# A change to a kernel

A Trainium2 kernel in raw Bass. Each change is traced through the code before it is run; then its result is given, and at the end why.

## The inputs

From the reference program:

~~~python
kernel_name = 'mk_flamingo_gated_d1_seqx_r8_f01f62'
~~~

The reference program's inputs, by name, type and shape:

~~~text
x: float32 [4, 256, 256]
fside_BxS2xS2_0: float32 [4, 256, 256]
ctx_1024: float32 [4, 256, 128]
g_xattn: float32 [1]
g_ffn: float32 [1]
L0_ffn_expert_wealth: float32 [8]
L0_ffn_conf_W: float32 [8, 256]
L0_ffn_conf_b: float32 [8]
L0_ffn_base_gate: float32 [256, 896]
L0_ffn_base_up: float32 [256, 896]
L0_ffn_base_down: float32 [896, 256]
L0_ffn_gate_A: float32 [8, 256, 64]
L0_ffn_gate_B: float32 [8, 64, 896]
L0_ffn_up_A: float32 [8, 256, 64]
L0_ffn_up_B: float32 [8, 64, 896]
L0_ffn_down_A: float32 [8, 896, 64]
L0_ffn_down_B: float32 [8, 64, 256]
~~~

## The kernel

This version passes the check below. Parts that the changes do not touch are left out, as marked.

~~~python
from contextlib import ExitStack
import concourse.bass as bass
from concourse import mybir
ALU = mybir.AluOpType
ACT = mybir.ActivationFunctionType
F32 = mybir.dt.float32
F32R = mybir.dt.float32r
I32 = mybir.dt.int32
U32 = mybir.dt.uint32
BF16 = mybir.dt.bfloat16
AX_X = mybir.AxisListType.X
P = 128
# ... lines 13 to 16 left out
BIG = 3.0e38
GE = 2
def pair_tiles(pairs, groups):
    return (pairs + groups * (P - 1)) // P
def products_of(m):
    def split_product(outs, hi, lo, whi, wlo, first, last):
        n = len(outs)
        for i in range(n):
            m.matmul(outs[i], hi, whi[i], start=first, stop=False, skip_group_check=True)
        for i in range(n):
            m.matmul(outs[i], hi, wlo[i], start=False, stop=False, skip_group_check=True)
        for i in range(n):
            ins = m.matmul(outs[i], lo, whi[i], start=False, stop=last, skip_group_check=True)
        return ins
    return split_product
def build(nc, x, fside, ctxw, g_xattn, g_ffn, wealth, conf_W, conf_b,
          base_gate, base_up, base_down, gate_A, gate_B, up_A, up_B, down_A, down_B, xn, gun, yg, out):
    NB, S, H = x.shape
    I2 = ctxw.shape[2]
    E, _, R = gate_A.shape
    I = base_gate.shape[1]
    ER = E * R
    SCALING = 16.0 / 64.0
    TB = S // P
    NT = NB * TB
    HC, EC, IC = H // P, ER // P, I // P
    IH = I // 2
    K = 2
    NG = K * NT
    PAIRS = NG * P
    G = E // GE
    GR = GE * R
    PT = pair_tiles(PAIRS, G)
# ... lines 50 to 53 left out
    with stack:
        def sem(name):
            return stack.enter_context(nc.semaphore(name))
        def sb(name, shape, dt=F32, scope=stack):
            return scope.enter_context(nc.sbuf_tensor(name, shape, dt))
        def ps(name, shape, dt=F32, scope=stack):
            return scope.enter_context(nc.psum_tensor(name, shape, dt))
        xs_all = sb("x_resid", [P, NT, H])
        ident = sb("ident", [P, P])
        identb = sb("identb", [P, P], BF16)
        stage1 = ExitStack()
# ... lines 65 to 71 stand in the diff
        WBg_lo = sb("WBg_lo", [P, G, I], F32R)
        WB_hi, WB_lo = (WBg_hi, WBu_hi), (WBg_lo, WBu_lo)
        WA_hi = sb("WA_hi", [P, HC, 2, G, GR], F32R)
        WA_lo = sb("WA_lo", [P, HC, 2, G, GR], F32R)
        WdA_hi = sb("WdA_hi", [P, IC, G, GR], F32R)
        WdA_lo = sb("WdA_lo", [P, IC, G, GR], F32R)
# ... lines 78 to 81 left out
        gid = sb("gid", [1, PT], I32)
        dest = sb("dest", [P, PT], I32)
        tok = sb("tok", [P, PT], I32)
        mask = sb("mask", [P, PT, GE])
# ... lines 86 to 92 left out
        with part1:
            def s1(name, shape, dt=F32):
                return sb(name, shape, dt, part1)
# ... lines 96 to 116 left out
            spread2 = s1("spread2", [P, NT])
            rstd2 = s1("rstd2", [P, NT])
            cW = s1("cW", [E, H])
            cWT_hi = s1("cWT_hi", [P, HC, E], F32R)
            cWT_lo = s1("cWT_lo", [P, HC, E], F32R)
            rows = s1("rows", [P, 2, E])
# ... lines 123 to 132 stand in the diff
            onesb = s1("onesb", [P, P], BF16)
            place = s1("place", [P, NG, G])
            placef = s1("placef", [P, NG])
# ... lines 136 to 143 stand in the diff
            fcol = s1("fcol", [P, P])
# ... lines 145 to 157 stand in the diff
            with linear:
                qT = sb("qT", [P, NB, 2, HC, S], BF16, linear)
            linear = ExitStack()
            with linear:
                atrow = sb("atrow", [P, NG, P], BF16, linear)
            sb("qT_rows", [P, NB, 2, HC, S], BF16, part1)
            x2T_hi = s1("x2T_hi", [P, NB, HC, S], F32R)
            x2T_lo = s1("x2T_lo", [P, NB, HC, S], F32R)
# ... lines 166 to 194 left out
        with psum:
            A = [ps(f"bank{i}", [P, 512], F32, psum) for i in range(8)]
# ... lines 197 to 202 left out
            pX = ps("pX", [P, 512], F32, psum)
        d_c, d_small = sem("d_c"), sem("d_small")
        d_x, d_w = [sem(f"d_x{b}") for b in range(NB)], [sem(f"d_w{b}") for b in range(NB)]
        d_xn = sem("d_xn")
# ... lines 207 to 217 left out
        s_t2, s_t2T, s_q2T, s_mm2, s_cbc, s_crow = sem("s_t2"), sem("s_t2T"), sem("s_q2T"), sem("s_mm2"), sem("s_cbc"), sem("s_crow")
        s_deq2, s_x1 = sem("s_deq2"), sem("s_x1")
        s_bg, s_bu, s_bgc, s_buc = sem("s_bg"), sem("s_bu"), sem("s_bgc"), sem("s_buc")
# ... lines 221 to 227 stand in the diff
        s_before0 = sem("s_before0")
        s_pickb, s_rank, s_atrow, s_attrib, s_sorted, s_plan = (sem("s_pickb"), sem("s_rank"), sem("s_atrow"), sem("s_attrib"),
                                                               sem("s_sorted"), sem("s_plan"))
        d_xin, d_y = sem("d_xin"), sem("d_y")
        d_bin = [sem("d_bin0"), sem("d_bin1")]
        s_gadd, s_uadd = sem("s_gadd"), sem("s_uadd")
        s_direct = sem("s_direct")
        s_xT, s_xhi, s_xlo = sem("s_xT"), sem("s_xhi"), sem("s_xlo")
        s_A, s_xac, s_xaT, s_xahi, s_xalo = sem("s_A"), sem("s_xac"), sem("s_xaT"), sem("s_xahi"), sem("s_xalo")
# ... lines 237 to 247 left out
        def add(moves, hi, lo, width):
# ... lines 249 to 270 left out
        CH_U = len(chunks)
# ... lines 272 to 274 left out
        CH_1 = len(chunks)
# ... lines 276 to 281 left out
        NCH = len(chunks)
# ... lines 283 to 285 left out
        PRE = NT - 2
# ... lines 287 to 293 left out
        def beta(b):
            return A[2 * b + 1]
# ... lines 296 to 303 left out
        def _(sp):
# ... lines 305 to 319 left out
            for b in range(NB):
                sp.wait_ge(s_sum[b], 1)
                sp.dma_start(ov[b], xs_all[:, TB * b:TB * (b + 1), :]).then_inc(d_out, 16)
            sp.wait_ge(d_out, 16 * NB)
        @block.gpsimd
        def _(pool):
            g = nc.gpsimd
            g.memset(ident[:, :], 0.0).then_inc(s_zero, 1)
            g.memset(ones[:, :], 1.0).then_inc(s_ones, 1)
            pool.wait_ge(s_zero, 1)
            g.affine_select(out=ident[:, :], in_=ident[:, :], compare_op=ALU.not_equal, fill=1.0, base=0,
                            pattern=[[-1, P]], channel_multiplier=1).then_inc(s_ident, 1)
            pool.wait_ge(s_ident, 1)
            g.tensor_copy(identb[:, :], ident[:, :]).then_inc(s_identb, 1)
            g.memset(before[:, :], 1.0).then_inc(s_before0, 1)
            pool.wait_ge(s_before0, 1)
            g.affine_select(out=before[:, :], in_=before[:, :], compare_op=ALU.is_ge, fill=0.0, base=-1,
                            pattern=[[1, P]], channel_multiplier=-1).then_inc(s_before, 1)
# ... lines 338 to 345 left out
            for i, value in enumerate((-0.5, 0.5)):
                g.memset(half[:, i, :], value).then_inc(s_half, 1)
            for e in range(E):
# ... lines 349 to 355 stand in the diff
                if n >= CH_1:
                    src = src.rearrange("p (c h) -> p c h", h=H)
                pool.wait_ge(s_whi, n + 1)
                g.tensor_tensor(lo, src, hi, ALU.subtract).then_inc(s_wlo, 1)
            lo_done = [0]
            def lo(count):
                for _ in range(count):
                    split_lo(lo_done[0])
                    lo_done[0] += 1
            def deviations(b, wide, made, root, rooted):
                ts = slice(TB * b, TB * (b + 1))
                pool.wait_ge(made, b + 1)
                g.tensor_tensor(root[:, ts], wide[:, ts], half[:, 0, 0:TB], ALU.pow).then_inc(rooted, 1)
# ... lines 369 to 372 left out
            def roots1(b):
                pool.wait_ge(s_ratio, b + 1)
                g.tensor_tensor(s_rs[:, b], tmp8[:, b, :].unsqueeze(1).to_broadcast([P, 2, HC]), half[:, :, :], ALU.pow).then_inc(s_srs, 1)
            def gated(b):
                pool.wait_ge(s_sg, b + 1)
                hq = dequantised(b)
                g.tensor_tensor(q2[:, b, 0:2, :], hq[:, :, 0:I2], hq[:, :, I2:2 * I2], ALU.mult).then_inc(s_a, 1)
            def roots2(b):
                pool.wait_ge(s_ratio2, b + 1)
                g.tensor_tensor(s_rs2[:, b], tmp4[:, b:b + 1].to_broadcast([P, 2]), half[:, :, 0], ALU.pow).then_inc(s_srs2, 1)
# ... lines 383 to 406 left out
            lo(1)
            gated(3)
            deviations2(1)
            lo(1)
            roots2(3)
            lo(4)
# ... lines 413 to 419 stand in the diff
                g.indirect_dma_start(out=xin[:, :], out_offset=None, in_=xn,
                                     in_offset=bass.IndirectOffsetOnAxis(ap=tok[:, j:j + 1], axis=0)).then_inc(d_xin, 16)
            def gather_base(j):
# ... lines 423 to 425 left out
                g.indirect_dma_start(out=bin_[:, j % 2].rearrange("p a i -> p (a i)"), out_offset=None, in_=gun,
                                     in_offset=bass.IndirectOffsetOnAxis(ap=tok[:, j:j + 1], axis=0)).then_inc(d_bin[j % 2], 16)
            def scatter(j):
                pool.wait_ge(s_yc, j + 1)
                g.indirect_dma_start(out=yg, out_offset=bass.IndirectOffsetOnAxis(ap=dest[:, j:j + 1], axis=0),
# ... lines 431 to 453 stand in the diff
                bt = slice(TB * b, TB * (b + 1))
                g.tensor_tensor(xs_all[:, bt, :], xs_all[:, bt, :], yr[:, 1, bt, :], ALU.add).then_inc(s_sum[b], 1)
        @block.scalar
        def _(act):
# ... lines 458 to 461 left out
            a.dma_start(cW[:, :], conf_W).then_inc(d_small, 16)
            a.dma_start(rows[:, 0, :], conf_b.rearrange("(a e) -> a e", a=1).to_broadcast([P, E])).then_inc(d_small, 16)
            a.dma_start(rows[:, 1, :], wealth.rearrange("(a e) -> a e", a=1).to_broadcast([P, E])).then_inc(d_small, 16)
            a.dma_start(gin[:, 0:1], g_xattn.rearrange("(a e) -> a e", a=1).to_broadcast([P, 1])).then_inc(d_small, 16)
            a.dma_start(gin[:, 1:2], g_ffn.rearrange("(a e) -> a e", a=1).to_broadcast([P, 1])).then_inc(d_small, 16)
            def split(count, end=CH_1):
                for _ in range(count):
# ... lines 469 to 471 left out
                    _, hi, _, width = chunks[n]
                    src = raw[:, n % RING, 0:width]
                    if n >= CH_1:
# ... lines 475 to 481 stand in the diff
            done = [0]
            def rows_scaled(b):
# ... lines 484 to 495 left out
            def integers_w(b):
                act.wait_ge(s_twT, b + 1)
                a.activation(qT[:, b, 1].rearrange("p c s -> p (c s)"), beta(b)[:, :], ACT.Identity, bias=rounder[:, 1:2]).then_inc(s_qw, 1)
            def scales_w(b):
                act.wait_ge(s_wbc, b + 1)
                a.copy(row_scales(b), beta(b)[:, 0:S]).then_inc(s_wrow, 1)
# ... lines 502 to 513 left out
            def scales_c(b):
                act.wait_ge(s_cbc, b + 1)
                a.copy(row_scales(b), alpha(b)[:, 0:S]).then_inc(s_crow, 1)
            def x2_hi(b):
# ... lines 518 to 526 stand in the diff
                base_store(t)
            def base_half(t, gu):
                made, copied = ((s_bg, s_bgc), (s_bu, s_buc))[gu]
                act.wait_ge(made, t + 1)
                if t >= 2 and gu == 0:
                    act.wait_ge(d_bn[t % 2], 16 * (t // 2))
                a.copy(brow[:, t % 2, gu].rearrange("p (a i) -> p a i", a=2), base_bank(t, gu)[:, :, 0:IH]).then_inc(copied, 1)
            def base_store(t):
                act.wait_ge(s_bgc, t + 1)
                act.wait_ge(s_buc, t + 1)
                a.dma_start(gun[t * P:(t + 1) * P, :], brow[:, t % 2].rearrange("p a i -> p (a i)")).then_inc(d_bn[t % 2], 16)
# ... lines 538 to 550 left out
            act.wait_ge(d_small, 80)
# ... lines 552 to 575 left out
            split(1)
            scales_w(3)
            x2_hi(0)
# ... lines 579 to 585 stand in the diff
            integers2(2)
            split(1)
# ... lines 588 to 594 stand in the diff
            base_half(1, 0)
            scales_c(3)
            split(1)
            base_half(1, 1)
            base_store(1)
# ... lines 600 to 624 stand in the diff
            split(2)
            base_half(5, 0)
# ... lines 627 to 638 stand in the diff
                    act.wait_ge(s_A, j)
                if isinstance(j, int) and j == 1:
                    act.wait_ge(s_direct, 1)
                a.copy(xT_hi[:, :, :].rearrange("p c q -> p (c q)"), pX[:, 0:H]).then_inc(s_xhi, 1)
            def xa_hi(j, first=False):
                act.wait_ge(s_xaT, j + 1)
                if not first:
                    act.wait_ge(s_u, j)
                a.copy(xaT_hi[:, :, :].rearrange("p a q -> p (a q)"), pX[:, H:H + 2 * P]).then_inc(s_xahi, 1)
            def group(j):
                src = gid[0:1, j:j + 1] if isinstance(j, int) else gid[0:1, bass.ds(j, 1)]
                return act.value_load(src, min_val=0, max_val=G - 1)
            def down_A_group(j, i, g):
                if isinstance(j, int) and j == 0:
                    act.wait_ge(s_wlo, CH_DA)
                else:
                    act.wait_ge(s_down, j)
                to, w = ((Wd_hi, WdA_hi), (Wd_lo, WdA_lo))[i]
                a.copy(to[:, :, H:H + GR], w[:, :, bass.ds(g, 1), :].rearrange("p c a r -> p c (a r)")).then_inc(s_Wd, 1)
            def silu(j):
                act.wait_ge(s_gadd, j + 1)
                a.activation(gb[:, :], gb[:, :], ACT.Silu).then_inc(s_silu, 1)
            def h_hi(j, first=False):
                act.wait_ge(s_hT, j + 1)
                if not first:
                    act.wait_ge(s_down, j)
                a.copy(hT_hi[:, :, :].rearrange("p c q -> p (c q)"),
                       pT[:, :, :].rearrange("p a q -> p (a q)")[:, 0:I]).then_inc(s_hhi, 1)
            def z_hi(j, first=False):
# ... lines 668 to 670 left out
                a.copy(zT_hi[:, :], pX[:, 0:P]).then_inc(s_zhi, 1)
            def tile(j, back2=True, back3=True, last=False):
# ... lines 673 to 676 left out
                down_A_group(j - 1, 0, g)
                down_A_group(j - 1, 1, g)
                if not last:
                    x_hi(j + 1)
# ... lines 681 to 696 stand in the diff
            tile(PT - 1, last=True)
            g = group(PT - 1)
            h_hi(PT - 1)
            z_hi(PT - 2)
            down_A_group(PT - 1, 0, g)
# ... lines 702 to 709 left out
        def _(dve):
# ... lines 711 to 713 left out
            def link(ins):
                ins.then_inc(s_chain, 1)
                chains[0] += 1
                dve.wait_ge(s_chain, chains[0])
# ... lines 718 to 793 left out
            def smooth2(b):
# ... lines 795 to 797 left out
                v.tensor_tensor(q2v, q2v, beta(b)[:, 0:2 * I2].rearrange("p (w q) -> p w q", w=2).unsqueeze(2).to_broadcast([P, 2, 2, I2]),
                                ALU.mult).then_inc(s_smooth2, 1)
# ... lines 800 to 806 left out
                v.tensor_scalar(sc2g[:, b, :], am[:, 0:TB], EPS, step[:, :], ALU.max, ALU.mult).then_inc(s_sc2g, 1)
# ... lines 808 to 815 left out
            def residual(b):
                dve.wait_ge(s_deq2, b + 1)
                xv_ = xs_all[:, 2 * b:2 * b + 2, :]
                v.tensor_tensor(xv_, xv_, dequantised(b), ALU.add).then_inc(s_x1, 1)
            def x2_lo(b):
# ... lines 821 to 831 stand in the diff
            stats1(1)
            normal1(0)
# ... lines 834 to 867 left out
            residual(1)
            dequantise1(3)
# ... lines 870 to 879 stand in the diff
            dequantise2(3)
            normal2(2)
            residual(3)
# ... lines 883 to 934 stand in the diff
            v.tensor_tensor(atrow[:, :, :], prow[:, :].unsqueeze(2).to_broadcast([P, NG, P]),
# ... lines 936 to 961 stand in the diff
            dve.wait_ge(s_share, 3)
            dve.wait_ge(d_xn, 16 * NB)
            def x_lo(j):
                dve.wait_ge(s_xhi, j + 1)
                v.tensor_tensor(xT_lo[:, :, :].rearrange("p c q -> p (c q)"), pX[:, 0:H],
                                xT_hi[:, :, :].rearrange("p c q -> p (c q)"), ALU.subtract).then_inc(s_xlo, 1)
# ... lines 968 to 972 left out
            def xa_mask(j, first=False):
                dve.wait_ge(s_A, j + 1)
                if not first:
                    dve.wait_ge(s_xaT, j)
                v.tensor_tensor(xa[:, :, :, :], pX[:, H:2 * H].rearrange("p (a e r) -> p a e r", a=2, e=GE), mask_of(j, 2),
                                ALU.mult).then_inc(s_xac, 1)
            def z_mask(j, first=False):
                dve.wait_ge(s_down, j + 1)
                if not first:
                    dve.wait_ge(s_zT, j)
                v.tensor_tensor(zb[:, :, :], pY[:, H:H + GR].rearrange("p (e r) -> p e r", e=GE), mask_of(j, 1),
                                ALU.mult).then_inc(s_zc, 1)
            def xa_lo(j):
                dve.wait_ge(s_xahi, j + 1)
                v.tensor_tensor(xaT_lo[:, :, :].rearrange("p a q -> p (a q)"), pX[:, H:H + 2 * P],
                                xaT_hi[:, :, :].rearrange("p a q -> p (a q)"), ALU.subtract).then_inc(s_xalo, 1)
            def halves(ap):
                return ap.rearrange("p (a i) -> p a i", a=2)
            def g_add(j, slot, first=False):
                dve.wait_ge(s_g, j + 1)
                if first:
                    v.tensor_copy(halves(gb[:, :]), pG[:, :, 0:IH]).then_inc(s_gadd, 1)
                    return
                dve.wait_ge(d_bin[slot], 8 * j + (0, 8)[slot])
                dve.wait_ge(s_h, j)
                v.tensor_tensor(halves(gb[:, :]), pG[:, :, 0:IH], halves(bin_[:, slot, 0, :]), ALU.add).then_inc(s_gadd, 1)
            def u_add(j, slot, first=False):
                dve.wait_ge(s_u, j + 1)
                if first:
                    v.tensor_copy(halves(hbuf[:, :]), pU[:, :, 0:IH]).then_inc(s_uadd, 1)
                    return
                dve.wait_ge(s_hT, j)
                v.tensor_tensor(halves(hbuf[:, :]), pU[:, :, 0:IH], halves(bin_[:, slot, 1, :]), ALU.add).then_inc(s_uadd, 1)
            def h_mul(j):
                dve.wait_ge(s_silu, j + 1)
                dve.wait_ge(s_uadd, j + 1)
                v.tensor_tensor(hbuf[:, :], hbuf[:, :], gb[:, :], ALU.mult).then_inc(s_h, 1)
            def h_lo(j):
                dve.wait_ge(s_hhi, j + 1)
                v.tensor_tensor(hT_lo[:, :, :].rearrange("p c q -> p (c q)"),
                                pT[:, :, :].rearrange("p a q -> p (a q)")[:, 0:I],
                                hT_hi[:, :, :].rearrange("p c q -> p (c q)"), ALU.subtract).then_inc(s_hlo, 1)
# ... lines 1015 to 1040 left out
            x_lo(1)
            for i in range(2):
                dve.wait_ge(d_bn[i], 16 * NT // 2)
            g_add(0, 0, True)
            xa_mask(1)
# ... lines 1046 to 1052 stand in the diff
                tile(j, 0)
                tile(j + 1, 1)
            tile(PT - 1, (PT - 1) % 2, last=True)
            z_lo(PT - 2)
            h_lo(PT - 1)
# ... lines 1058 to 1061 left out
            for b in range(NB):
                dve.wait_ge(d_rows[b][0], 16)
                for t in range(TB * b, TB * (b + 1)):
                    v.scalar_tensor_tensor(out=xs_all[:, t, :], in0=yr[:, 0, t, :], scalar=share[:, 0, t:t + 1],
                                           in1=xs_all[:, t, :], op0=ALU.mult, op1=ALU.add).then_inc(s_out1, 1)
# ... lines 1067 to 1074 left out
        def _(pe):
# ... lines 1076 to 1154 left out
            def logit_weights_T():
                pe.wait_ge(d_small, 80)
                pe.wait_ge(s_deq2, 1)
                for c in range(HC):
                    ins = m.transpose(beta(0)[:, c * E:(c + 1) * E], cW[:, c * P:(c + 1) * P], ident[0:E, 0:E])
                ins.then_inc(s_cWTp, 1)
            split_product = products_of(m)
            def logits(b):
                pe.wait_ge(s_x2lo, b + 1)
# ... lines 1164 to 1172 stand in the diff
                                     [Wbase_hi[:, gu, c, i * IH:(i + 1) * IH] for i in range(2)],
                                     [Wbase_lo[:, gu, c, i * IH:(i + 1) * IH] for i in range(2)], c == 0, last)
            def base_half(t, gu):
# ... lines 1176 to 1182 stand in the diff
                        pe.wait_ge(s_buc, t)
                elif gu == 0:
                    if t == TB:
                        pe.wait_ge(s_buc, t)
# ... lines 1187 to 1193 stand in the diff
                for c in range(HC):
                    if t == 0:
                        pe.wait_ge(s_wlo, 2 * (gu * HC + c + 1))
                    ins = base_product(base_bank(t, gu), gu, c, x2T_hi[:, b, c, q], x2T_lo[:, b, c, q], c == HC - 1)
                ins.then_inc(made, 1)
            def base(t):
                base_half(t, 0)
                base_half(t, 1)
# ... lines 1202 to 1261 left out
            base_half(1, 1)
            x2_T(2)
            base_half(2, 0)
            logits(2)
# ... lines 1266 to 1277 stand in the diff
            pe.wait_ge(s_before, 2)
            pe.wait_ge(s_onesb, 1)
            CNT = NG * G
            pf = pickb[:, :, :].rearrange("p g e -> p (g e)")
            m.matmul(A[7][:, 0:CNT], beforeb[:, :], pf, start=True, stop=True)
            for d in range(1, NG):
                m.matmul(A[7][:, d * G:CNT], onesb[:, :], pf[:, 0:CNT - d * G], start=False, stop=True, skip_group_check=True)
            for g in range(NG):
# ... lines 1286 to 1302 stand in the diff
            def x_T(j):
                pe.wait_ge(d_xin, 16 * (j + 1))
                for c in range(HC):
                    ins = m.transpose(pX[:, c * P:(c + 1) * P], xin[:, c * P:(c + 1) * P], ident[:, :])
                ins.then_inc(s_xT, 1)
            def project_A(j, e):
                pe.wait_ge(s_xlo, j + 1)
                for c in range(HC):
                    wsl = [w[:, c, :, bass.ds(e, 1), :].rearrange("p a g r -> p a (g r)") for w in (WA_hi, WA_lo)]
                    ins = split_product([pX[:, H:2 * H].rearrange("p (a r) -> p a r", a=2)], xT_hi[:, c, :], xT_lo[:, c, :],
                                        [wsl[0]], [wsl[1]], c == 0, c == HC - 1)
                ins.then_inc(s_A, 1)
            def xa_T(j):
                pe.wait_ge(s_xac, j + 1)
                for gu in range(2):
                    ins = m.transpose(pX[:, H + gu * P:H + (gu + 1) * P], xa[:, gu].rearrange("p e r -> p (e r)"), ident[:, :])
                ins.then_inc(s_xaT, 1)
            def expand_B(j, gu, halves_, e, first=False):
                if halves_[0] == 0:
                    if gu == 0:
                        pe.wait_ge(s_xalo, j + 1)
# ... lines 1324 to 1333 left out
            def h_T(j, first=False):
                pe.wait_ge(s_h, j + 1)
                if not first:
                    pe.wait_ge(s_hlo, j)
                for c in range(IC):
                    ins = m.transpose(pT[:, c // 4, (c % 4) * P:(c % 4 + 1) * P], hbuf[:, c * P:(c + 1) * P], ident[:, :])
                ins.then_inc(s_hT, 1)
            def down_products(j, chunks_, first=False):
# ... lines 1342 to 1357 left out
            def down_B_products(j, e):
                pe.wait_ge(s_zlo, j + 1)
                wsl = [w[:, bass.ds(e, 1), :].rearrange("p a w -> p (a w)") for w in (WdB_hi, WdB_lo)]
                split_product([pY[:, 0:H]], zT_hi[:, :], zT_lo[:, :], [wsl[0]], [wsl[1]], False, True).then_inc(s_y, 1)
            def tile(j, back2=True, last=False):
# ... lines 1363 to 1379 left out
                down_products(j - 1, range(IC - 1, IC), not back2)
                h_T(j)
            def direct(gu):
                pe.wait_ge((s_bgc, s_buc)[gu], NT)
                for c in range(HC):
# ... lines 1385 to 1404 stand in the diff
                tile(j)
                tile(j + 1)
            tile(PT - 1, last=True)
            z_T(PT - 2)
            down_B_products(PT - 2, group(PT - 2))
# ... lines 1410 to 1429 left out
    for name, rows, cols in (("normed", tokens, shape[2]), ("base_products", tokens, 2 * inputs['L0_ffn_base_gate'].shape[1]),
                             ("results", pairs + 128 * tiles, shape[2])):
# ... lines 1432 to 1436 left out
~~~

## The check

Each version is built for the chip and then run in the instruction-level simulator with its race detector on. The run must end, and the outputs must be finite and agree with the reference within bounds. A version can fail by a data race, a semaphore race, a deadlock, NaN or inf, wrong values, a read of memory that it has not written, or a refusal by the build. The simulator fills memory that was never written with NaN and refuses most reads of bytes that still belong to an earlier tile.

## Change 1, to the kernel above

~~~diff
--- before.py
+++ after.py
@@ -65,7 +65,6 @@
         with stage1:
             q1 = sb("q1", [P, 4, NB, H], F32, stage1)
             q2 = sb("q2", [P, NB, 4, I2], F32, stage1)
-            confT = sb("confT", [E, NB, S], F32, stage1)
         WBu_hi = sb("WBu_hi", [P, G, I], F32R)
         WBu_lo = sb("WBu_lo", [P, G, I], F32R)
         WBg_hi = sb("WBg_hi", [P, G, I], F32R)
@@ -123,10 +122,10 @@
             gin = s1("gin", [P, 2])
             rounder = s1("rounder", [P, 2])
             bids = s1("bids", [P, NT, E])
-            eq = s1("eq", [P, NT, E])
             pick = s1("pick", [P, K, NT, E])
             pickb = s1("pickb", [P, NG, G], BF16)
-            gp = s1("gp", [P, NG, G])
+            code = s1("code", [P, NG])
+            gnum = s1("gnum", [P, NG])
             par = s1("par", [P, NG])
             before = s1("before", [P, P])
             beforeb = s1("beforeb", [P, P], BF16)
@@ -136,8 +135,6 @@
             ptile = s1("ptile", [P, NG])
             prow = s1("prow", [P, NG])
             csum = s1("csum", [P, 3, 2 * G])
-            tiles_g = s1("tiles_g", [P, G])
-            start_g = s1("start_g", [P, G])
             icol = s1("icol", [P, P], I32)
             irow = s1("irow", [P, 1], I32)
             ipad = s1("ipad", [P, PT], I32)
@@ -145,13 +142,14 @@
             frow = s1("frow", [P, 1])
             fpad = s1("fpad", [P, PT])
             attile = s1("attile", [P, NG, PT])
-            attrib = s1("attrib", [P, NG, 4, PT], BF16)
-            sorted_ = s1("sorted", [P, 4, PT])
+            attrib = s1("attrib", [P, NG, 2, PT], BF16)
+            sorted_ = s1("sorted", [P, 2, PT])
+            second_e = s1("second_e", [P, PT])
+            empty = s1("empty", [P, PT])
             destf = s1("destf", [P, PT])
             past = s1("past", [1, PT, G])
             gidf = s1("gidf", [1, PT])
             best = s1("best", [P, 2, NT])
-            key = s1("key", [P, NT])
             tiebreak = s1("tiebreak", [P, E])
             dif = s1("dif", [P, NT])
             linear = ExitStack()
@@ -221,7 +219,7 @@
         d_bn = [sem("d_bn0"), sem("d_bn1")]
         s_var2, s_rstd2, s_x2 = sem("s_var2"), sem("s_rstd2"), sem("s_x2")
         s_x2Tp, s_x2hi, s_x2lo, s_cWTp, s_cWT = sem("s_x2Tp"), sem("s_x2hi"), sem("s_x2lo"), sem("s_cWTp"), sem("s_cWT")
-        s_confT, s_confTc, s_conf = sem("s_confT"), sem("s_confTc"), sem("s_conf")
+        s_confT, s_gid = sem("s_confT"), sem("s_gid")
         s_logit, s_sig, s_dif, s_share = sem("s_logit"), sem("s_sig"), sem("s_dif"), sem("s_share")
         s_zero, s_warm, s_rounder, s_half, s_eps = sem("s_zero"), sem("s_warm"), sem("s_rounder"), sem("s_half"), sem("s_eps")
         s_before, s_onesb, s_iota = sem("s_before"), sem("s_onesb"), sem("s_iota")
@@ -349,7 +347,7 @@
                 g.memset(tiebreak[:, e:e + 1], float(E - e)).then_inc(s_tiebreak, 1)
             g.iota(icol[:, :], pattern=[[1, P]], base=0, channel_multiplier=0).then_inc(s_iota, 1)
             g.iota(irow[:, :], pattern=[[1, 1]], base=0, channel_multiplier=1).then_inc(s_iota, 1)
-            g.iota(ipad[:, :], pattern=[[P, PT]], base=PAIRS, channel_multiplier=1).then_inc(s_iota, 1)
+            g.iota(ipad[:, :], pattern=[[P, PT]], base=PAIRS + P, channel_multiplier=1).then_inc(s_iota, 1)
             def split_lo(n):
                 _, hi, lo, width = chunks[n]
                 src = raw[:, n % RING, 0:width]
@@ -413,7 +411,7 @@
             deviations2(2)
             lo(1)
             deviations2(3)
-            lo(CH_1 - lo_done[0])
+            lo(CH_U - lo_done[0])
             def gather(j):
                 if j:
                     pool.wait_ge(s_xT, j)
@@ -431,23 +429,24 @@
                                      in_=yb[:, :], in_offset=None).then_inc(d_y, 16)
             pool.wait_ge(s_plan, 1)
             pool.wait_ge(d_xn, 16 * NB)
-            pool.wait_ge(s_share, 3)
             gather(0)
+            lo(5)
             gather(1)
+            lo(CH_1 - lo_done[0])
+            pool.wait_ge(s_buc, NT)
+            for n in range(CH_1, NCH):
+                split_lo(n)
+            gather(2)
             for i in range(2):
                 pool.wait_ge(d_bn[i], 16 * NT // 2)
             pool.wait_ge(s_direct, 1)
             gather_base(1)
             gather_base(2)
-            for n in range(CH_1, NCH):
-                split_lo(n)
-            for j in range(1, PT + 3):
-                if 2 <= j < PT:
+            for j in range(3, PT + 3):
+                if j < PT:
                     gather(j)
-                if 3 <= j < PT:
                     gather_base(j)
-                if j >= 3:
-                    scatter(j - 3)
+                scatter(j - 3)
             for b in range(0, NB, 2):
                 pool.wait_ge(s_out1, TB * (b + 1))
                 pool.wait_ge(s_second, b // 2 + 1)
@@ -475,7 +474,7 @@
                         src = src.rearrange("p (c h) -> p c h", h=H)
                     if n == CH_U:
                         act.wait_ge(d_xn, 16 * NB)
-                        act.wait_ge(s_conf, 1)
+                        act.wait_ge(s_logit, NB)
                     act.wait_ge(d_raw[n % RING], landed[n])
                     a.copy(hi, src).then_inc(s_whi, 1)
                     done[0] += 1
@@ -518,9 +517,6 @@
                 act.wait_ge(s_x2Tp, b + 1)
                 a.dma_start(xn[b * S:(b + 1) * S, :].rearrange("(t p) h -> p t h", p=P), q1[:, 0:2, b, :]).then_inc(d_xn, 16)
                 a.copy(x2T_hi[:, b].rearrange("p c s -> p (c s)"), alpha(b)[:, :]).then_inc(s_x2hi, 1)
-            def conf_rows(b):
-                act.wait_ge(s_confT, b + 1)
-                a.copy(confT[:, b, :], beta(b)[0:E, 0:S]).then_inc(s_confTc, 1)
             def base_out(t):
                 for gu in range(2):
                     base_half(t, gu)
@@ -579,7 +575,6 @@
             split(1)
             silu1(3)
             split(2)
-            conf_rows(0)
             scaled2(2)
             base_half(0, 0)
             x2_hi(1)
@@ -588,7 +583,6 @@
             scaled2(3)
             base_half(0, 1)
             base_store(0)
-            conf_rows(1)
             scales_c(2)
             integers2(3)
             split(1)
@@ -600,25 +594,23 @@
             split(1)
             x2_hi(2)
             base_half(2, 0)
-            conf_rows(2)
             x2_hi(3)
             a.activation(warm[:, :], gates[:, 0:1], ACT.Sigmoid).then_inc(s_warm, 1)
             base_half(2, 1)
             base_store(2)
-            conf_rows(3)
             split(1)
-            act.wait_ge(s_logit, 1)
-            a.activation(bids[:, :, :], bids[:, :, :], ACT.Sigmoid).then_inc(s_sig, 1)
+            act.wait_ge(s_logit, NB)
+            a.activation(A[4][:, 0:NT * E], bids[:, :, :].rearrange("p t e -> p (t e)"), ACT.Sigmoid).then_inc(s_sig, 1)
             split(2)
             base_half(3, 0)
             split(1)
             base_half(3, 1)
             base_store(3)
-            split(2)
-            base_half(4, 0)
             act.wait_ge(s_dif, 1)
             a.activation(share[:, 0, :], dif[:, :], ACT.Sigmoid).then_inc(s_share, 1)
             a.activation(share[:, 1, :], dif[:, :], ACT.Sigmoid, scale=-1.0).then_inc(s_share, 1)
+            split(1)
+            base_half(4, 0)
             split(2)
             base_half(4, 1)
             base_store(4)
@@ -627,12 +619,6 @@
             split(2)
             base_half(5, 1)
             base_store(5)
-            split(CH_1)
-            for t in range(PRE, NT):
-                base_out(t)
-            act.wait_ge(s_plan, 1)
-            act.wait_ge(d_xn, 16 * NB)
-            act.wait_ge(s_share, 3)
             def x_hi(j):
                 act.wait_ge(s_xT, j + 1)
                 if not (isinstance(j, int) and j == 0):
@@ -681,16 +667,30 @@
                 silu(j)
                 if not last:
                     xa_hi(j + 1)
+            base_half(6, 0)
+            act.wait_ge(s_plan, 1)
+            act.wait_ge(d_xn, 16 * NB)
             x_hi(0)
+            split(CH_1)
+            base_half(6, 1)
+            base_store(6)
+            base_half(7, 0)
             xa_hi(0, first=True)
+            base_half(7, 1)
+            base_store(7)
             a.activation(warm[:, :], gates[:, 0:1], ACT.Silu).then_inc(s_warm, 1)
+            split(NCH - CH_1, NCH)
+            act.wait_ge(s_gid, 1)
+            g = group(0)
+            down_A_group(0, 0, g)
+            down_A_group(0, 1, g)
             x_hi(1)
-            for i in range(2):
-                act.wait_ge(d_bn[i], 16 * NT // 2)
-            split(NCH - CH_1, NCH)
             silu(0)
             xa_hi(1)
-            tile(1, back2=False)
+            x_hi(2)
+            h_hi(0, True)
+            silu(1)
+            xa_hi(2)
             tile(2, back3=False)
             with act.Fori(3, PT - 1) as j:
                 tile(j)
@@ -821,11 +821,23 @@
                 dve.wait_ge(s_x2hi, b + 1)
                 v.tensor_tensor(x2T_lo[:, b].rearrange("p c s -> p (c s)"), alpha(b)[:, :],
                                 x2T_hi[:, b].rearrange("p c s -> p (c s)"), ALU.subtract).then_inc(s_x2lo, 1)
+            def logits_in(b):
+                dve.wait_ge(s_confT, b + 1)
+                if b == 0:
+                    dve.wait_ge(d_small, 80)
+                v.tensor_tensor(bids[:, TB * b:TB * (b + 1), :], beta(b)[:, 0:TB * E].rearrange("p (t e) -> p t e", t=TB),
+                                rows[:, 0, :].unsqueeze(1).to_broadcast([P, TB, E]), ALU.add).then_inc(s_logit, 1)
             def logit_weights():
                 dve.wait_ge(s_cWTp, 1)
                 pc = beta(0)[:, 0:HC * E].rearrange("p (c e) -> p c e", c=HC)
                 link(v.tensor_copy(cWT_hi[:, :, :], pc))
                 v.tensor_tensor(cWT_lo[:, :, :], pc, cWT_hi[:, :, :], ALU.subtract).then_inc(s_cWT, 1)
+            dve.wait_ge(s_iota, 3)
+            v.tensor_copy(fcol[:, :], icol[:, :])
+            v.tensor_copy(frow[:, :], irow[:, :])
+            v.tensor_copy(fpad[:, :], ipad[:, :])
+            link(v.memset(csum[:, :, :], 0.0))
+            link(v.tensor_scalar(gnum[:, :], fcol[:, 0:NG], 1.0, None, ALU.add))
             dve.wait_ge(s_eps, 3)
             stats1(0)
             weights_amax(0)
@@ -870,10 +882,12 @@
             stats2(1)
             x2_lo(0)
             normal2(1)
+            logits_in(0)
             smooth2(2)
             gated_amax(3)
             smooth2(3)
             x2_lo(1)
+            logits_in(1)
             dequantise2(2)
             residual(2)
             stats2(2)
@@ -883,52 +897,45 @@
             stats2(3)
             x2_lo(2)
             normal2(3)
+            logits_in(2)
             x2_lo(3)
-            def row(r):
-                return rows[:, r, :].unsqueeze(1).to_broadcast([P, NT, E])
+            logits_in(3)
+            bid = A[4][:, 0:NT * E].rearrange("p (t e) -> p t e", t=NT)
+            eq = A[4][:, NT * E:2 * NT * E].rearrange("p (t e) -> p t e", t=NT)
+            key = A[4][:, 2 * NT * E:2 * NT * E + NT]
             def per_tile(ap):
                 return ap.unsqueeze(2).to_broadcast([P, NT, E])
-            dve.wait_ge(s_conf, 1)
-            dve.wait_ge(d_small, 80)
-            v.tensor_tensor(bids[:, :, :], A[4][:, 0:NT * E].rearrange("p (t e) -> p t e", t=NT), row(0), ALU.add).then_inc(s_logit, 1)
             dve.wait_ge(s_sig, 1)
             dve.wait_ge(s_tiebreak, E)
             tiebreak_b = tiebreak[:, :].unsqueeze(1).to_broadcast([P, NT, E])
-            link(v.tensor_tensor(bids[:, :, :], bids[:, :, :], row(1), ALU.mult))
+            link(v.tensor_tensor(bid, bid, rows[:, 1, :].unsqueeze(1).to_broadcast([P, NT, E]), ALU.mult))
             for k in range(K):
-                link(v.tensor_reduce(best[:, k, :], bids[:, :, :], AX_X, ALU.max))
-                link(v.tensor_tensor(eq[:, :, :], bids[:, :, :], per_tile(best[:, k, :]), ALU.is_equal))
-                link(v.tensor_tensor(eq[:, :, :], eq[:, :, :], tiebreak_b, ALU.mult))
-                link(v.tensor_reduce(key[:, :], eq[:, :, :], AX_X, ALU.max))
-                link(v.tensor_tensor(pick[:, k], tiebreak_b, per_tile(key[:, :]), ALU.is_equal))
+                link(v.tensor_reduce(best[:, k, :], bid, AX_X, ALU.max))
+                link(v.tensor_tensor(eq, bid, per_tile(best[:, k, :]), ALU.is_equal))
+                link(v.tensor_tensor(eq, eq, tiebreak_b, ALU.mult))
+                link(v.tensor_reduce(key, eq, AX_X, ALU.max))
+                link(v.tensor_tensor(pick[:, k], tiebreak_b, per_tile(key), ALU.is_equal))
                 if k == 0:
-                    link(v.scalar_tensor_tensor(out=bids[:, :, :], in0=pick[:, k], scalar=-BIG, in1=bids[:, :, :],
-                                                op0=ALU.mult, op1=ALU.add))
-                else:
-                    v.tensor_tensor(dif[:, :], best[:, 0, :], best[:, 1, :], ALU.subtract).then_inc(s_dif, 1)
+                    link(v.scalar_tensor_tensor(out=bid, in0=pick[:, k], scalar=-BIG, in1=bid, op0=ALU.mult, op1=ALU.add))
             pick_ = pick[:, :, :, :].rearrange("p k t (g a) -> p (k t) g a", a=GE)
-            link(v.tensor_reduce(gp[:, :, :], pick_, AX_X, ALU.add))
-            v.tensor_copy(pickb[:, :, :], gp[:, :, :]).then_inc(s_pickb, 1)
-            v.tensor_reduce(par[:, :], pick_[:, :, :, 1], AX_X, ALU.add)
-            dve.wait_ge(s_iota, 3)
-            v.tensor_copy(fcol[:, :], icol[:, :])
-            v.tensor_copy(frow[:, :], irow[:, :])
-            v.tensor_copy(fpad[:, :], ipad[:, :])
-            link(v.memset(csum[:, :, :], 0.0))
+            v.tensor_reduce(pickb[:, :, :], pick_, AX_X, ALU.max).then_inc(s_pickb, 1)
+            v.tensor_tensor(dif[:, :], best[:, 0, :], best[:, 1, :], ALU.subtract).then_inc(s_dif, 1)
+            link(v.tensor_reduce(par[:, :], pick_[:, :, :, 1], AX_X, ALU.add))
+            link(v.scalar_tensor_tensor(out=code[:, :], in0=par[:, :], scalar=float(NG), in1=gnum[:, :], op0=ALU.mult, op1=ALU.add))
             dve.wait_ge(s_rank, 1)
+            dve.wait_ge(s_pickb, 1)
             CNT = NG * G
             def floor_of(out_, in_, plus):
                 link(v.tensor_scalar(out_, in_, 1.0 / P, plus - 0.5 + 0.5 / P, ALU.mult, ALU.add))
                 link(v.tensor_scalar(out_, out_, ROUND, ROUND, ALU.add, ALU.subtract))
-            floor_of(tiles_g[:, :], A[7][:, CNT:CNT + G], 1.0 - 1.0 / P)
-            link(v.tensor_copy(csum[:, 0, G:2 * G], tiles_g[:, :]))
+            floor_of(csum[:, 0, G:2 * G], A[7][:, CNT:CNT + G], 1.0 - 1.0 / P)
             for i, d in enumerate((1, 2)):
                 link(v.tensor_tensor(csum[:, i + 1, G:2 * G], csum[:, i, G:2 * G], csum[:, i, G - d:2 * G - d], ALU.add))
             ends = csum[:, 2, G:2 * G]
-            link(v.tensor_tensor(start_g[:, :], ends, tiles_g[:, :], ALU.subtract))
-            link(v.scalar_tensor_tensor(out=place[:, :, :], in0=start_g[:, :].unsqueeze(1).to_broadcast([P, NG, G]), scalar=float(P),
+            starts = csum[:, 2, G - 1:2 * G - 1]
+            link(v.scalar_tensor_tensor(out=place[:, :, :], in0=starts.unsqueeze(1).to_broadcast([P, NG, G]), scalar=float(P),
                                         in1=A[7][:, 0:CNT].rearrange("p (g e) -> p g e", g=NG), op0=ALU.mult, op1=ALU.add))
-            link(v.tensor_tensor(place[:, :, :], place[:, :, :], gp[:, :, :], ALU.mult))
+            link(v.tensor_tensor(place[:, :, :], place[:, :, :], pickb[:, :, :], ALU.mult))
             link(v.tensor_reduce(placef[:, :], place[:, :, :], AX_X, ALU.add))
             floor_of(ptile[:, :], placef[:, :], 0.0)
             link(v.scalar_tensor_tensor(out=prow[:, :], in0=ptile[:, :], scalar=-float(P), in1=placef[:, :], op0=ALU.mult, op1=ALU.add))
@@ -936,26 +943,26 @@
                             fcol[:, :].unsqueeze(1).to_broadcast([P, NG, P]), ALU.is_equal).then_inc(s_atrow, 1)
             link(v.tensor_tensor(attile[:, :, :], ptile[:, :].unsqueeze(2).to_broadcast([P, NG, PT]),
                                  fcol[:, 0:PT].unsqueeze(1).to_broadcast([P, NG, PT]), ALU.is_equal))
-            v.tensor_tensor(attrib[:, :, 0, :], attile[:, :, :], fcol[:, 0:NG].unsqueeze(2).to_broadcast([P, NG, PT]), ALU.mult)
-            v.tensor_scalar(attrib[:, :, 1, :], attile[:, :, :], frow[:, :], None, ALU.mult)
-            v.tensor_tensor(attrib[:, :, 2, :], attile[:, :, :], par[:, :].unsqueeze(2).to_broadcast([P, NG, PT]), ALU.mult)
-            v.tensor_copy(attrib[:, :, 3, :], attile[:, :, :]).then_inc(s_attrib, 1)
+            v.tensor_tensor(attrib[:, :, 0, :], attile[:, :, :], code[:, :].unsqueeze(2).to_broadcast([P, NG, PT]), ALU.mult)
+            v.tensor_scalar(attrib[:, :, 1, :], attile[:, :, :], frow[:, :], None, ALU.mult).then_inc(s_attrib, 1)
+            dve.wait_ge(s_sorted, 1)
+            link(v.tensor_copy(sorted_[:, :, :], A[6][:, 0:2 * PT].rearrange("p (a j) -> p a j", a=2)))
+            link(v.tensor_scalar(second_e[:, :], sorted_[:, 0, :], float(NG) + 0.5, None, ALU.is_gt))
+            link(v.scalar_tensor_tensor(out=destf[:, :], in0=sorted_[:, 0, :], scalar=float(P), in1=sorted_[:, 1, :],
+                                        op0=ALU.mult, op1=ALU.add))
+            link(v.scalar_tensor_tensor(out=destf[:, :], in0=second_e[:, :], scalar=-float(P * NG), in1=destf[:, :],
+                                        op0=ALU.mult, op1=ALU.add))
+            link(v.scalar_tensor_tensor(out=empty[:, :], in0=sorted_[:, 0, :], scalar=0.5, in1=fpad[:, :], op0=ALU.is_lt, op1=ALU.mult))
+            link(v.tensor_tensor(destf[:, :], destf[:, :], empty[:, :], ALU.add))
+            link(v.tensor_scalar(dest[:, :], destf[:, :], -float(P), None, ALU.add))
+            v.tensor_scalar(tok[:, :], dest[:, :], NT * P - 1, None, ALU.bitwise_and).then_inc(s_plan, 1)
             link(v.tensor_tensor(past[:, :, :], fcol[0:1, 0:PT].unsqueeze(2).to_broadcast([1, PT, G]),
                                  ends[0:1].unsqueeze(1).to_broadcast([1, PT, G]), ALU.is_ge))
             link(v.tensor_reduce(gidf[:, :], past[:, :, :], AX_X, ALU.add))
             link(v.tensor_scalar(gidf[:, :], gidf[:, :], float(G - 1), None, ALU.min))
-            v.tensor_copy(gid[:, :], gidf[:, :])
-            dve.wait_ge(s_sorted, 1)
-            link(v.tensor_copy(sorted_[:, :, :], A[6][:, 0:4 * PT].rearrange("p (a j) -> p a j", a=4)))
-            v.tensor_scalar(mask[:, :, 1], sorted_[:, 2, :], SCALING, None, ALU.mult)
-            v.tensor_scalar(mask[:, :, 0], sorted_[:, 2, :], -SCALING, SCALING, ALU.mult, ALU.add)
-            link(v.scalar_tensor_tensor(out=destf[:, :], in0=sorted_[:, 0, :], scalar=float(P), in1=sorted_[:, 1, :],
-                                        op0=ALU.mult, op1=ALU.add))
-            link(v.tensor_tensor(sorted_[:, 3, :], sorted_[:, 3, :], fpad[:, :], ALU.mult))
-            link(v.tensor_tensor(destf[:, :], destf[:, :], fpad[:, :], ALU.add))
-            link(v.tensor_tensor(destf[:, :], destf[:, :], sorted_[:, 3, :], ALU.subtract))
-            link(v.tensor_copy(dest[:, :], destf[:, :]))
-            v.tensor_scalar(tok[:, :], dest[:, :], NT * P - 1, None, ALU.bitwise_and).then_inc(s_plan, 1)
+            v.tensor_copy(gid[:, :], gidf[:, :]).then_inc(s_gid, 1)
+            v.tensor_scalar(mask[:, :, 1], second_e[:, :], SCALING, None, ALU.mult)
+            v.tensor_scalar(mask[:, :, 0], second_e[:, :], -SCALING, SCALING, ALU.mult, ALU.add)
             dve.wait_ge(s_share, 2)
             v.tensor_scalar(share[:, :, :], share[:, :, :], gates[:, 1:2], None, ALU.mult).then_inc(s_share, 1)
             dve.wait_ge(s_plan, 1)
@@ -1046,7 +1053,14 @@
             u_add(0, 0, True)
             xa_lo(1)
             h_mul(0)
-            tile(1, 1, back2=False)
+            g_add(1, 1)
+            x_lo(2)
+            h_lo(0)
+            u_add(1, 1)
+            h_mul(1)
+            xa_mask(2)
+            xa_lo(2)
+            z_mask(0, True)
             tile(2, 0, back3=False)
             tile(3, 1)
             with dve.Fori(4, PT - 2, 2) as j:
@@ -1164,9 +1178,11 @@
                 pe.wait_ge(s_deq2, b + 1)
                 if b == 0:
                     pe.wait_ge(s_cWT, 1)
-                for c in range(HC):
-                    ins = split_product([beta(b)[0:E, 0:S]], cWT_hi[:, c, :], cWT_lo[:, c, :],
-                                        [x2T_hi[:, b, c, :]], [x2T_lo[:, b, c, :]], c == 0, c == HC - 1)
+                for j in range(TB):
+                    q = slice(j * P, (j + 1) * P)
+                    for c in range(HC):
+                        ins = split_product([beta(b)[:, j * E:(j + 1) * E]], x2T_hi[:, b, c, q], x2T_lo[:, b, c, q],
+                                            [cWT_hi[:, c, :]], [cWT_lo[:, c, :]], c == 0, c == HC - 1)
                 ins.then_inc(s_confT, 1)
             def base_product(pp, gu, c, x_hi, x_lo, last):
                 return split_product([pp[:, i, 0:IH] for i in range(2)], x_hi, x_lo,
@@ -1176,7 +1192,7 @@
                 b, q = t // TB, slice((t % TB) * P, (t % TB + 1) * P)
                 made = (s_bg, s_bu)[gu]
                 if t < TB:
-                    pe.wait_ge(s_confTc, 1)
+                    pe.wait_ge(s_logit, 1)
                     if gu:
                         pe.wait_ge(s_bgc, t + 1)
                     elif t:
@@ -1187,7 +1203,7 @@
                     pe.wait_ge(s_bgc, t)
                 else:
                     if t == TB:
-                        pe.wait_ge(s_confTc, 2)
+                        pe.wait_ge(s_logit, 2)
                     pe.wait_ge(s_buc, t)
                 if t % TB == 0 and gu == 0:
                     pe.wait_ge(s_x2lo, b + 1)
@@ -1266,12 +1282,6 @@
             x2_T(3)
             base_half(2, 1)
             logits(3)
-            pe.wait_ge(s_confTc, NB)
-            pe.wait_ge(s_x2lo, 3)
-            for t in range(NT):
-                q = (t % TB) * P
-                ins = m.transpose(A[4][:, t * E:(t + 1) * E], confT[:, t // TB, q:q + P], ident[0:E, 0:E])
-            ins.then_inc(s_conf, 1)
             base_half(3, 0)
             base_half(3, 1)
             pe.wait_ge(s_pickb, 1)
@@ -1286,17 +1296,14 @@
                 ins = m.matmul(A[7][:, CNT:CNT + G], onesb[:, :], pickb[:, g, :], start=False, stop=(g == NG - 1), skip_group_check=True)
             ins.then_inc(s_rank, 1)
             base(4)
-            base(5)
-            base_half(6, 0)
             pe.wait_ge(s_atrow, 1)
             pe.wait_ge(s_attrib, 1)
             for g in range(NG):
-                ins = m.matmul(A[6][:, 0:4 * PT], atrow[:, g, :], attrib[:, g].rearrange("p a j -> p (a j)"),
+                ins = m.matmul(A[6][:, 0:2 * PT], atrow[:, g, :], attrib[:, g].rearrange("p a j -> p (a j)"),
                                start=(g == 0), stop=(g == NG - 1))
             ins.then_inc(s_sorted, 1)
-            base_half(6, 1)
-            base(7)
-            pe.wait_ge(s_plan, 1)
+            base(5)
+            base_half(6, 0)
             def group(j):
                 src = gid[0:1, j:j + 1] if isinstance(j, int) else gid[0:1, bass.ds(j, 1)]
                 return pe.value_load(src, min_val=0, max_val=G - 1)
@@ -1385,20 +1392,33 @@
                     ins = base_product((pG, pU)[gu], gu, c, xT_hi[:, c, :], xT_lo[:, c, :], False)
                 return ins
             x_T(0)
+            base_half(6, 1)
+            pe.wait_ge(s_gid, 1)
             pe.wait_ge(s_wlo, CH_A)
             project_A(0, group(0))
-            direct(0)
+            base_half(7, 0)
             xa_T(0)
-            direct(1).then_inc(s_direct, 1)
+            base_half(7, 1)
             pe.wait_ge(s_xalo, 1)
             x_T(1)
+            direct(0)
+            direct(1).then_inc(s_direct, 1)
             e = group(0)
             expand_B(0, 0, (0, 1), e, first=True)
             project_A(1, group(1))
             expand_B(0, 1, (0, 1), e, True)
             xa_T(1)
+            e = group(1)
+            expand_B(1, 0, (0, 1), e)
+            x_T(2)
+            expand_B(1, 1, (0, 1), e)
             h_T(0, True)
-            tile(1, back2=False)
+            down_products(0, range(0, 3), True)
+            project_A(2, group(2))
+            down_products(0, range(3, IC - 1), True)
+            xa_T(2)
+            down_products(0, range(IC - 1, IC), True)
+            h_T(1)
             tile(2)
             tile(3)
             with pe.Fori(4, PT - 2, 2) as j:
~~~

### Trace

**Step 1. The hunks in order.**
- Allocation: `confT`, `eq`, `gp`, `tiles_g`, `start_g` and `key` go. `code`, `gnum`, `second_e` and `empty` come. `attrib` and `sorted_` shrink from 4 planes to 2.
- Semaphores: `s_conf` and `s_confTc` go, `s_gid` comes.
- Pool: iota base becomes `PAIRS + P`, `lo` stops at `CH_U` before the plan, the gathers interleave with the splits, and the `s_share` wait goes.
- ACT: `conf_rows` goes, the sigmoid writes `A[4]`, base halves 6 and 7 come after `s_plan`, and `tile(1)` is unrolled.
- DVE: `logits_in` is added, routing runs in `A[4]`, the plan is recoded, and `s_plan` comes earlier.
- PE: logits come directly with tokens on partitions, the transposes go, the sorted product moves up, and the tail is interleaved.

**Step 2. Shapes.** `pX` is 512 wide and holds `H:2 * H`, so H=256. `xa` split in two P-wide transposes gives GR=128 and R=64. Shifts 1 and 2 covering a prefix fit G=4, E=8. With NT=8 and TB=2, NG=16, PAIRS=2048 and PT=(2048+508)//128=19.

**Step 3. Logits.** Does `beta(b)` keep both column groups? For j=0, columns 0:8 finish all c before j=1 starts on 8:16. The second `start=True` clears written-bits over the bank, but the Trainium skill's PSUM page says the data stays, and group 0 takes no later accumulation. The output is [128 tokens, 8], with x2T as stationary operand and `cWT` as moving. `s_confT` rises once per b. `logits_in(b)` waits for b+1, adds `conf_b` from `rows` (`d_small` ≥ 80), and fills `bids`, two tiles per b. The sigmoid waits `s_logit` ≥ 4, so every slice has been written.

**Step 4. Can `logits_in` stall DVE for ever?** The old ACT queue held `conf_rows(0)`, a wait on the same `s_confT`, before `scaled2(2)`, and `conf_rows(1)` before `scales_c(2)`. So `logits(0)` could not depend on `scaled2(2)`. DVE now waits just before `smooth2(2)`, the step feeding that scaling. Some PE lines here are left out; the printed ones show no cycle. `base_half(0,0)` waits `s_logit` 1 and t==TB waits 2, covering the DVE reads of `beta(0)` and `beta(1)`.

**Step 5. `A[4]` as scratch.** This is `alpha(2)`. Its last readers, `x2_hi(2)` on ACT and `x2_lo(2)` on DVE, precede `s_logit`=4. bid takes columns 0:64, eq 64:128, key 128:136, all fp32. Does any vector instruction take two PSUM tensors, the second of which the chip would read as zeros? `eq` from bid and `best` has one; eq times `tiebreak` one; `pick` from tiebreak and key one; the `-BIG` step takes `pick` from SBUF and bid from PSUM. Each operand set is legal, and each step is linked.

**Step 6. `pickb`.** A max reduction straight to BF16 holds 0 or 1, and each (k, t) row has one pick, so max equals the old add. No sum is made at low precision. DVE's own re-read in `place` has `dve.wait_ge(s_pickb, 1)`.

**Step 7. Prefix sums.** `csum[:, 2, G-1]` lies in the zeroed left half, since writes touch only `G:2 * G`. `starts` is therefore 0, e0, e0+e1, and so on, an exclusive prefix. The memset moved to the front and is linked.

**Step 8. Plan values.** code = par·16 + g + 1, at most 32 and exact in BF16. Pair g=0, row 5, odd expert: code 17 exceeds 16.5, destf = 2176+5−2048 = 133, dest 5. Pair g=15, even: code 16 stays below 16.5 and dest = 1920+row. An empty slot has code 0 and row 0, and takes fpad = 2176+128j+p; dest = 2048+128j+p, at most 4479 of 4480 rows. `tok` masks with 1023. The values hold.

**Step 9. `mask` and `gid`.** `mask` is written after `s_plan` without a link; does `xa_mask` read it unordered? The later `share` operation raises `s_share` to 3 and DVE waits `dve.wait_ge(s_share, 3)`, which covers it. PE and ACT load `gid` only after `s_gid`.

**Step 10. Weight ring before the plan.** Pool stops at `CH_U`. `s_plan` needs `s_sorted`, which needs `base(4)`, which needs ACT copies through `base_half(3,1)`. Later ACT splits may wait for ring slots, but Pool resumes after `s_plan`, which does not need them. The ring size and early split counts are left out.

**Step 11. Middle interleave.** PE: x_T(0), base(6,1), project_A(0), base(7,0), xa_T(0), base(7,1). ACT: base(6,0), x_hi(0), split to `CH_1`, base(6,1), base(7,0), xa_hi(0), base(7,1). Base(7,0) needs `s_bgc`=7, already copied; base(7,1) needs `s_buc`=7, copied after base(6,1). Pool's gather(1) needs only `s_xT`=1, and its remaining `lo` calls then reach `CH_1`. Its wait for `s_buc`=8 is met by ACT's base(7,1), ahead of the last splits. No cycle.

**Step 12. Unrolled tile 1.** gather(2) follows the last `split_lo`, whose `s_whi` comes from ACT's split ahead of `x_hi(1)`. x_T(2) sits between the expansions; x_hi(2) has `s_A`=2. h_T(0) needs `s_h`=1. DVE: g_add(1) has `d_bin[1]`=16, h_lo(0) follows h_hi(0), u_add(1) has `s_hT`=1, and h_mul(1) has `s_silu`=2. project_A(2) has `s_xlo`=3, z_mask(0) has `s_down`=1. The down product's A columns were written by `down_A_group(0, …)` earlier on ACT. `x_hi(1)` still waits `s_direct`, so direct's reads of `xT_hi` are safe.

**Step 13. Memory shared between phases.** ACT drops its `d_bn` wait before writing `Wd_hi`, and Pool puts `s_buc` ≥ NT in its place before `Wd_lo`. `s_buc` shows the PE products and ACT copies done, not the last `brow` store. Does `Wd` lie over `brow`? Likewise `s_plan` now precedes reads of `fcol`, `csum` and `second_e`, while gather(0) may fill `xin`; and x2T is still read while `xT_hi` is written. The allocation of `xin`, `xT_hi`, `brow` and `Wd_hi` is left out, so no overlap can be shown. DVE's `d_bn` wait before `g_add(0)` remains, as does Pool's before `gather_base`.

**Step 14. Stage-1 overlay.** `WBu` can reuse the space of `q1` and `q2`. ACT waits `d_xn` in full and `s_logit`=NB at `CH_U`; Pool's low halves follow `s_whi`. The removed `confT` needs nothing.

**Step 15. Weighing.** Arithmetic, operand rules, PSUM banks and wait chains all close. The remaining risk is a data race through an unseen overlay from step 13. The riskiest visible new access is the sigmoid write into `A[4]`, closed by `act.wait_ge(s_logit, NB)`. The forecast is a pass.

Verdict before the run: it passes the check (chance of passing: 66 in 100).

### Result

The version passed the check. It also gave the right result on a Trainium2 chip.

## Why change 1 passed

A near version failed with a data race:

~~~text
PsumBankConflict: PSUM bank conflict (core 0): PE WRITE(pX) and the earlier DVE READ(pX) both use PSUM bank 7, partitions 0-31, and nothing orders them: the earlier instruction is DVE instruction #227 and engine PE is only synchronized with DVE instructions through #226.
Prior Instruction I-1478 : DVE TensorTensor wait:S[s_A]>=1 out=[dt.float32@xa_set:[[256, 128], [1, 256]]] in=[dt.float32@pX_set+256:[[512, 128], [1, 256]], dt.float32@mask_set:[[38, 128], [0, 2], [1, 2], [0, 64]]] op=AluOpType.mult  update:S[s_xac]++1
[cut]
~~~

From that version to this one:

~~~diff
--- before.py
+++ after.py
@@ -1398,7 +1398,8 @@
             project_A(0, group(0))
             base_half(7, 0)
-            x_T(1)
             xa_T(0)
             base_half(7, 1)
+            pe.wait_ge(s_xalo, 1)
+            x_T(1)
             direct(0)
             direct(1).then_inc(s_direct, 1)
~~~

The change moves base products in among `x_T(0)`, `project_A(0)`, `xa_T(0)` and `x_T(1)` on PE. `x_T(1)` writes `pX[:, 0:H]`; for tile 0, DVE and ACT read `pX[:, H:2 * H]`, in the same bank. The columns are disjoint, but the PSUM skill page says that two engines on one bank and quadrant at once collide whatever the address.

Here `xa_T(0)` comes first and waits for `s_xac` 1, so `xa_mask(0)` has finished reading. Then `pe.wait_ge(s_xalo, 1)` holds `x_T(1)` until `xa_lo(0)` has read; that in turn waits for `s_xahi` from `xa_hi(0)`.

The near version issued `x_T(1)` before `xa_T(0)`, without that wait. Its message names DVE I-1478, waiting `s_A` >= 1 and updating `s_xac`, which is `xa_mask(0)`, against a PE write of `pX`. That write is the moved `x_T(1)`: it comes before `xa_T(0)`, which waits for `s_xac`, and the lines that differ move only it and add the wait. PE was ordered only through DVE #226, likely `x_lo(0)`, which `project_A(0)` awaits. The wait also stood in the kernel before this change.

The new `x_T(2)` is covered likewise: `expand_B(1, 0, (0, 1), e)` ahead of it waits `s_xalo` 2. The routing holds as well: logits, codes and `starts` reproduce the plan.

The trace in hindsight. The forecast was right, but no step examined the `pX` ordering that the near version broke. Step 11 stops its PE list before `pe.wait_ge(s_xalo, 1)` and `x_T(1)`; step 12 places x_T(2) "between the expansions" without naming the `s_xalo` 2 wait. Step 15's "PSUM banks" close therefore lacks support for `pX`.

Step 1 is false in "base halves 6 and 7 come after `s_plan`": `base_half(6, 0)` stands before `act.wait_ge(s_plan, 1)`. The recounted plan numbers in steps 2 and 8 hold.

Steps 4, 5, 10 and 13 rest partly on left-out lines: `scaled2`, `alpha`, the base banks, the ring, the allocation. The run found no fault from the doubts of steps 10 and 13.

To carry over. When PE work is reordered around a PSUM bank holding two column ranges, check every other engine's read of either range and find the wait that puts it before the next PE write to that bank.
